# A change to a kernel

A Trainium2 kernel in raw Bass. Each change is traced through the code before it is run; then its result is given, and at the end why.

## The inputs

From the reference program:

~~~python
kernel_name = 'mk_adj_resnorm_d2_adj_r2_101dca'
_drawn_inputs = setup_inputs
def setup_inputs(seed: int=0):
    np.random.seed(seed)
    _w = jnp.asarray
    def _rec_inputs():
        import jax
        import jax.numpy as jnp
        _gk = jax.random.key(seed)
        x = -0.0003929 + 0.9999 * jax.random.normal(jax.random.fold_in(_gk, 1), (8, 1024, 256), jnp.float32)
        _a = jax.random.bernoulli(jax.random.fold_in(_gk, 2), 0.015625, (8, 1024, 1024))
        _a = jnp.logical_or(_a, jnp.swapaxes(_a, -1, -2))
        _a = jnp.logical_or(_a, jnp.eye(1024, dtype=bool))
        _af = _a.astype(jnp.float32)
        _af = _af * jax.random.uniform(jax.random.fold_in(_gk, 3), (8, 1024, 1024), jnp.float32, 0.05, 1)
        adj = _af
        return (x, adj)
    x, adj = _rec_inputs()
    def _L0_gnn_setup():
        import jax, jax.numpy as jnp
        import numpy as np
        EPS = 1e-06
        key = jax.random.key(seed)
        k1, k2, k3 = jax.random.split(key, 3)
        B, N, F, O = (8, 2048, 256, 256)
        x = jax.random.normal(k1, (B, N, F), dtype=jnp.float32)
        adj = jax.random.uniform(k2, (B, N, N), dtype=jnp.float32)
        W = jax.random.normal(k3, (O, 2 * F), dtype=jnp.float32) * (1.0 / np.sqrt(2 * F))
        return {'x': x, 'adj': adj, 'W': W}
    _L0_gnn_all = _L0_gnn_setup()
    _L0_gnn_in = {k: v for k, v in _L0_gnn_all.items() if k in ('W',)}
    del _L0_gnn_all
    def _L1_gnn_setup():
        import jax, jax.numpy as jnp
        import numpy as np
        N = 4096
        F = 256
        C = 256
        key = jax.random.key(seed)
        k1, k2, k3 = jax.random.split(key, 3)
        X = jax.random.normal(k1, (1, N, F), dtype=jnp.float32)
        A = jax.random.uniform(k2, (1, N, N), dtype=jnp.float32)
        kernel = jax.random.normal(k3, (F, C), dtype=jnp.float32) * (1.0 / np.sqrt(F))
        bias = jnp.zeros((C,), dtype=jnp.float32)
        return {'X': X, 'A': A, 'kernel': kernel, 'bias': bias}
    _L1_gnn_all = _L1_gnn_setup()
    _L1_gnn_in = {k: v for k, v in _L1_gnn_all.items() if k in ('kernel', 'bias')}
    del _L1_gnn_all
    return {'x': x, 'adj': adj, 'L0_gnn_W': _L0_gnn_in['W'], 'L1_gnn_kernel': _L1_gnn_in['kernel'], 'L1_gnn_bias': _L1_gnn_in['bias']}
def setup_inputs(seed=0):
    import zlib
    import numpy as np
    out = dict(_drawn_inputs(seed))
    spreads = {'L1_gnn_bias': (0.0, 0.1)}
    factors = {}
    for name, (base, spread) in spreads.items():
        noise = np.random.default_rng([zlib.crc32(name.encode()), seed]).standard_normal(out[name].shape)
        drawn = base * np.exp(spread * noise) if base else spread * noise
        out[name] = jnp.asarray(drawn.astype(out[name].dtype))
    for name, factor in factors.items():
        out[name] = (out[name] * factor).astype(out[name].dtype)
    return out
~~~

## The kernel

This version passes the check below.

~~~python
import concourse.bass as bass
from concourse import mybir
from contextlib import ExitStack
F32 = mybir.dt.float32
F32R = mybir.dt.float32r
ALU = mybir.AluOpType
ACT = mybir.ActivationFunctionType
P = 128
B, N, F = 8, 1024, 256
T = N // P
FT = F // P
H = 2
NH = N // H
TH = T // H
CH = 4
JC = T // CH
NB = 4
NR = 4
XP = 2
WARM = 14
LINE = 128
HALF = LINE // 8
PART = (slice(0, NH // 2), slice(NH // 2, NH))
DEG_EPS = 1e-6
LN_EPS = 1e-5
def gnn_two_layers(nc, adjT, adjN, x, xT, w, k, bias, out):
    ctx = ExitStack()
    with ctx:
        def sb(name, shape, dt=F32, align=32):
            return ctx.enter_context(nc.sbuf_tensor(name, shape, dt, align_bytes=align))
        def sem(name):
            return ctx.enter_context(nc.semaphore(name))
        raw = sb("adj_raw", [P, H, T, NH], F32, LINE)
        a_hi = sb("adj_hi", [P, H * T * NH], F32R, LINE)
        a_lo = sb("adj_lo", [P, H * T * NH], F32R, LINE)
        x_hi = sb("x_hi", [P, T, F], F32R, LINE)
        x_lo = sb("x_lo", [P, T, F], F32R, LINE)
        xt_hi = sb("xt_hi", [P, T, FT, P], F32R, LINE)
        xt_lo = sb("xt_lo", [P, T, FT, P], F32R, LINE)
        gath_hi = sb("gath_hi", [P, FT, N], F32R, LINE)
        gath_lo = sb("gath_lo", [P, FT, N], F32R, LINE)
        x1s_hi = sb("x1s_hi", [P, T, F], F32R, LINE)
        x1s_lo = sb("x1s_lo", [P, T, F], F32R, LINE)
        x_sb = sb("x_sb", [P, T, F])
        xt_raw = sb("xt_raw", [P, T, FT, P])
        x1 = sb("x1", [P, T, F])
        nat = sb("adj_nat", [P, NR, N])
        diag = sb("adj_diag", [P, T, P])
        pad = sb("pad", [P, HALF], F32, LINE)
        w_hi = sb("w_hi", [P, FT, 2 * F], F32R)
        w_lo = sb("w_lo", [P, FT, 2 * F], F32R)
        k_hi = sb("k_hi", [P, FT, F], F32R)
        k_lo = sb("k_lo", [P, FT, F], F32R)
        bias_sb = sb("bias_sb", [P, F])
        u1 = sb("u1", [P, 2, F])
        ident = sb("ident", [P, 1, P])
        deg = sb("deg", [P, T])
        deg_c = sb("deg_c", [P, TH])
        rdeg = sb("rdeg", [P, TH])
        stats = sb("stats", [P, TH, 6])
        smean = sb("smean", [P, TH])
        dmean = sb("dmean", [P, TH])
        dmean2 = sb("dmean2", [P, TH])
        cv = sb("cv", [P, TH])
        v = sb("rs_value", [P, 2 * TH])
        s = sb("rs_root", [P, 2 * TH])
        r = sb("rs_recip", [P, 2 * TH])
        c = sb("rs_corr", [P, 2 * TH])
        d = sb("rs_sum", [P, 2 * TH])
        dh = sb("dh", [P, H, 2 * TH])
        rstd1 = sb("rstd1", [P, TH])
        nb = sb("nb", [P, TH])
        w_raw = x1[:, 0:2 * FT, :].rearrange("p (f o) c -> p f (o c)", f=FT)
        k_raw = u1
        ring_a = ctx.enter_context(nc.psum_tensor("ring_a", [P, NB, 512], F32))
        ring_b = ctx.enter_context(nc.psum_tensor("ring_b", [P, NB, 512], F32))
        w_loaded, k_loaded, bias_loaded = sem("w_loaded"), sem("k_loaded"), sem("bias_loaded")
        xt0_loaded = [sem(f"xt0_loaded{i}") for i in range(XP)]
        xt_loaded = sem("xt_loaded")
        x_first_loaded = [sem(f"x_first_loaded{h}") for h in range(H)]
        raw_first_loaded = [sem(f"raw_first_loaded{i}") for i in range(CH)]
        x_loaded = [sem(f"x_loaded{h}") for h in range(H)]
        raw_loaded = [[sem(f"raw_loaded{h}{i}") for i in range(CH)] for h in range(H)]
        nat_loaded = [sem(f"nat_loaded{i}") for i in range(NR)]
        x1_free = [sem(f"x1_free{h}") for h in range(H)]
        warm_ready = sem("warm_ready")
        ident_zero, ident_done = sem("ident_zero"), sem("ident_done")
        w_hi_done, w_lo_done = sem("w_hi_done"), sem("w_lo_done")
        k_hi_done, k_lo_done = sem("k_hi_done"), sem("k_lo_done")
        x_first_hi, x_first_lo = sem("x_first_hi"), sem("x_first_lo")
        adj_first_hi, adj_first_lo = sem("adj_first_hi"), sem("adj_first_lo")
        x_hi_done, x_lo_done = sem("x_hi_done"), sem("x_lo_done")
        xt_hi_done, xt_lo_done = sem("xt_hi_done"), sem("xt_lo_done")
        adj_hi_done, adj_lo_done = sem("adj_hi_done"), sem("adj_lo_done")
        diag_ready = sem("diag_ready")
        diag_hi_done, diag_lo_done = sem("diag_hi_done"), sem("diag_lo_done")
        deg_done, deg_read = sem("deg_done"), sem("deg_read")
        deg_clamped, rdeg_done = sem("deg_clamped"), sem("rdeg_done")
        agg_done, agg_hi_done, agg_lo_done = sem("agg_done"), sem("agg_hi_done"), sem("agg_lo_done")
        proj0_done, proj0_scaled, proj0_read = sem("proj0_done"), sem("proj0_scaled"), sem("proj0_read")
        resid0_done = sem("resid0_done")
        stats_done = sem("stats_done")
        dmean_done, dmean2_done = sem("dmean_done"), sem("dmean2_done")
        var_ready = sem("var_ready")
        root_done = sem("root_done")
        recip_done, corr_done, sum_done = sem("recip_done"), sem("corr_done"), sem("sum_done")
        rstd_done, nb_done = sem("rstd_done"), sem("nb_done")
        x1_done = sem("x1_done")
        x1s_hi_done, x1s_lo_done = sem("x1s_hi_done"), sem("x1s_lo_done")
        g_done, g_hi_done, g_lo_done = sem("g_done"), sem("g_hi_done"), sem("g_lo_done")
        proj1_done, proj1_read = sem("proj1_done"), sem("proj1_read")
        resid1_done = sem("resid1_done")
        out_done = sem("out_done")
        last_out_done = sem("last_out_done")
        block = ctx.enter_context(nc.Block())
        def xt_pieces(t, first, end):
            return t[:, first * T // XP:end * T // XP, :, :].rearrange("p t f c -> p (t f c)")
        def xt_source(n, first, end):
            return xT[n, first:end].rearrange("q p m -> p q m")
        def xt_target(first, end):
            return xt_pieces(xt_raw, first, end).rearrange("p (q m) -> p q m", q=end - first)
        def x_half(t, h):
            return t[:, h * TH:(h + 1) * TH, :]
        def adj_block(t, h, j, i0, n):
            at = (h * T + j) * NH + i0
            return t[:, at:at + n]
        def adj_chunk(t, h, i):
            at = (h * T + i * JC) * NH
            return t[:, at:at + JC * NH]
        def raw_chunk(h, i):
            return raw[:, h, i * JC:(i + 1) * JC, :].rearrange("p j m -> p (j m)")
        def adj_diagonal(t, h):
            step = NH + P
            at = h * T * NH + h * TH * NH
            back = 0 if h == 0 else TH * step - TH * NH
            flat = t[:, at - back:at - back + TH * step]
            return flat.rearrange("p (q m) -> p q m", m=step)[:, :, back:back + P]
        def x_pair(t, i):
            return t[:, i * JC:(i + 1) * JC, :]
        def gath(t, n):
            h, f = n // FT, n % FT
            return t[:, f, h * NH:(h + 1) * NH]
        def last_g1(f, i):
            return ring_b[:, FT + f, 0:NH // 2] if i == 0 else ring_a[:, 2 + f, 0:NH // 2]
        def proj1_bank(t):
            return ring_a[:, t % NB, 0:F]
        def last_proj1_bank(t):
            return ring_a[:, t % NB, 0:F] if t % NB < 2 else ring_b[:, t % NB - 2, 0:F]
        @block.sync
        def _(sp):
            def load_adj(n, h, chunks=range(CH)):
                for i in chunks:
                    sp.dma_start(raw[:, h, i * JC:(i + 1) * JC, :],
                                 adjT[n, h, :, i * JC:(i + 1) * JC, :]).then_inc(raw_loaded[h][i], 16)
            def load_x(n, h):
                sp.dma_start(x_half(x_sb, h), x_half(x[n], h)).then_inc(x_loaded[h], 16)
            def load_rows(n, t):
                i = t % NR
                sp.dma_start(nat[:, i, :], adjN[n, :, t, :]).then_inc(nat_loaded[i], 16)
            def store(b, h):
                sp.wait_ge(out_done, b * H + h + 1)
                sp.dma_start(x_half(out[b], h), x_half(x1, h)).then_inc(x1_free[h], 16)
            for i in range(CH):
                loaded = x_first_loaded[i // 2] if i % 2 == 0 else x_loaded[i // 2]
                sp.dma_start(x_pair(x_sb, i), x_pair(x[0], i)).then_inc(loaded, 16)
                sp.dma_start(raw[:, 0, JC * i, :], adjT[0, 0, :, JC * i, :]).then_inc(raw_first_loaded[i], 16)
                sp.dma_start(raw[:, 0, JC * i + 1, :],
                             adjT[0, 0, :, JC * i + 1, :]).then_inc(raw_loaded[0][i], 16)
            sp.dma_start(w_raw, w).then_inc(w_loaded, 16)
            sp.dma_start(xt_target(0, 1), xt_source(0, 0, 1)).then_inc(xt0_loaded[0], 16)
            load_rows(0, 0)
            load_adj(0, 1)
            for t in range(1, NR):
                load_rows(0, t)
            sp.dma_start(xt_target(1, XP), xt_source(0, 1, XP)).then_inc(xt0_loaded[1], 16)
            sp.dma_start(k_raw[:], k).then_inc(k_loaded, 16)
            sp.dma_start(bias_sb[:], bias).then_inc(bias_loaded, 16)
            for t in range(NR, T):
                sp.wait_ge(deg_done, t - NR + 1)
                load_rows(0, t)
            def batch(b, more, first=False):
                for h in range(H):
                    sp.wait_ge(diag_ready, b * H + h + 1)
                    load_adj(b + 1, h)
                if first:
                    sp.wait_ge(xt_lo_done, XP)
                    sp.dma_start(xt_target(0, XP), xt_source(1, 0, XP)).then_inc(xt_loaded, 16)
                else:
                    store(b - 1, 1)
                for h in range(H):
                    sp.wait_ge(resid0_done, b * (T // 2) + TH // 2 * (h + 1))
                    load_x(b + 1, h)
                for t in range(NR):
                    sp.wait_ge(deg_done, b * T + NR + t + 1)
                    load_rows(b + 1, t)
                if more:
                    sp.wait_ge(xt_lo_done, b * XP + 2 * XP)
                    sp.dma_start(xt_target(0, XP), xt_source(b + 2, 0, XP)).then_inc(xt_loaded, 16)
                store(b, 0)
                for t in range(NR, T):
                    sp.wait_ge(deg_done, b * T + T + t - NR + 1)
                    load_rows(b + 1, t)
            batch(0, True, True)
            with sp.Fori(1, B - 2) as b:
                batch(b, True)
            batch(B - 2, False)
            store(B - 2, 1)
            store(B - 1, 0)
            for first, ready, n in ((T - 2, last_out_done, 1), (TH, out_done, B * H)):
                sp.wait_ge(ready, n)
                sp.dma_start(out[B - 1, :, first:first + 2, :],
                             x1[:, first:first + 2, :]).then_inc(x1_free[1], 16)
            for h in range(H):
                sp.wait_ge(x1_free[h], 16 * (B + 1 + h))
        @block.gpsimd
        def _(pool):
            nc.gpsimd.memset(ident[:], 0.0).then_inc(ident_zero, 1)
            pool.wait_ge(ident_zero, 1)
            nc.gpsimd.affine_select(out=ident[:, 0, :], in_=ident[:, 0, :], compare_op=ALU.not_equal,
                                    fill=1.0, base=0, pattern=[[-1, P]],
                                    channel_multiplier=1).then_inc(ident_done, 1)
        @block.scalar
        def _(act):
            def copy(o, i):
                return nc.scalar.activation(o, i, ACT.Copy)
            def split_adj(n, h, i):
                act.wait_ge(raw_loaded[h][i], 16 * (n + 1))
                copy(adj_chunk(a_hi, h, i), raw_chunk(h, i)).then_inc(adj_hi_done, 1)
            def split_x(n, h):
                act.wait_ge(x_loaded[h], 16 * (n + 1))
                copy(x_half(x_hi, h), x_half(x_sb, h)).then_inc(x_hi_done, 1)
            def split_xt(i):
                copy(xt_pieces(xt_hi, i, i + 1), xt_pieces(xt_raw, i, i + 1)).then_inc(xt_hi_done, 1)
            def degree(n, t):
                act.wait_ge(nat_loaded[t % NR], 16 * (n * (T // NR) + t // NR + 1))
                nc.scalar.activation(nat[:, t % NR, :], nat[:, t % NR, :], ACT.Copy,
                                     accum_out=deg[:, t:t + 1]).then_inc(deg_done, 1)
            def read_agg(b, n):
                act.wait_ge(agg_done, b * 4 + n + 1)
                copy(gath(gath_hi, n), ring_b[:, n, :]).then_inc(agg_hi_done, 1)
            def read_g(b, n):
                act.wait_ge(g_done, b * 4 + n + 1)
                copy(gath(gath_hi, n), ring_b[:, n, :]).then_inc(g_hi_done, 1)
            def read_last_g1(b, n, f, i):
                act.wait_ge(g_done, b * 4 + n + 1)
                copy(gath(gath_hi, FT + f)[:, PART[i]], last_g1(f, i)).then_inc(g_hi_done, 1)
            def root(b, step, m):
                act.wait_ge(var_ready, b * 4 + step + 1)
                nc.scalar.activation(s[:, 0:m], v[:, 0:m], ACT.Sqrt, scale=0.25).then_inc(root_done, 1)
            def scale_proj0(b, h, tiles=range(TH)):
                act.wait_ge(rdeg_done, b * H + h + 1)
                act.wait_ge(x1_free[h], 16 * (b + 1))
                for q in tiles:
                    t = h * TH + q
                    act.wait_ge(proj0_done, b * T + t + 1)
                    nc.scalar.activation(x1[:, t, :], ring_a[:, t % NB, F:2 * F], ACT.Copy,
                                         scale=rdeg[:, q:q + 1]).then_inc(proj0_scaled, 1)
            def norm0(b, h):
                act.wait_ge(nb_done, b * 4 + h + 1)
                def round_x1s(q):
                    t = h * TH + q
                    act.wait_ge(x1_done, b * T + t + 1)
                    nc.scalar.activation(x1s_hi[:, t, :], x1[:, t, :], ACT.Copy,
                                         scale=dh[:, h, q:q + 1]).then_inc(x1s_hi_done, 1)
                for q in range(TH):
                    t = h * TH + q
                    nc.scalar.activation(x1[:, t, :], x1[:, t, :], ACT.Identity,
                                         scale=dh[:, h, TH + q:TH + q + 1],
                                         bias=nb[:, q:q + 1]).then_inc(x1_done, 1)
                    if q > 0:
                        round_x1s(q - 1)
                round_x1s(TH - 1)
            def norm1(b, h, tiles=range(TH)):
                act.wait_ge(nb_done, b * 4 + H + h + 1)
                for q in tiles:
                    t = h * TH + q
                    last = nc.scalar.activation(x1[:, t, :], x1[:, t, :], ACT.Identity,
                                                scale=rstd1[:, q:q + 1], bias=nb[:, q:q + 1])
                last.then_inc(out_done, 1)
            def diagonal(b, h):
                act.wait_ge(agg_done, b * 4 + FT * (h + 1))
                act.wait_ge(diag_ready, b * H + h + 1)
                copy(adj_diagonal(a_hi, h), diag[:, h * TH:(h + 1) * TH, :]).then_inc(diag_hi_done, 1)
            def batch(b, more, first=False):
                if first:
                    scale_proj0(b, 0)
                    act.wait_ge(xt0_loaded[1], 16)
                    split_xt(1)
                    read_agg(b, 2)
                    act.wait_ge(k_loaded, 16)
                    copy(k_hi[:], k_raw[:]).then_inc(k_hi_done, 1)
                    for t in range(NR, T - 1):
                        degree(b, t)
                    read_agg(b, 3)
                else:
                    scale_proj0(b, 0, [0])
                    degree(b, T - 2)
                    scale_proj0(b, 0, [1])
                    degree(b, T - 1)
                    scale_proj0(b, 0, [2, 3])
                    norm1(b - 1, 1)
                    read_agg(b, 2)
                root(b, 0, 2 * TH)
                if first:
                    degree(b, T - 1)
                else:
                    read_agg(b, 3)
                norm0(b, 0)
                scale_proj0(b, 1)
                diagonal(b, 1)
                root(b, 1, 2 * TH)
                norm0(b, 1)
                if not more:
                    finish(b)
                    return
                for h in range(H):
                    act.wait_ge(agg_done, b * 4 + 4)
                    split_x(b + 1, h)
                act.wait_ge(xt_loaded, 16 * (b + 1))
                act.wait_ge(proj0_done, b * T + T)
                for i in range(XP):
                    split_xt(i)
                read_g(b, 0)
                read_g(b, 1)
                split_adj(b + 1, 0, 0)
                split_adj(b + 1, 0, 1)
                read_g(b, 2)
                split_adj(b + 1, 0, 2)
                split_adj(b + 1, 0, 3)
                read_g(b, 3)
                split_adj(b + 1, 1, 0)
                root(b, 2, TH)
                for i in range(1, CH):
                    split_adj(b + 1, 1, i)
                norm1(b, 0)
                act.wait_ge(deg_read, b * H + H)
                for t in range(NR):
                    degree(b + 1, t)
                read_agg(b + 1, 0)
                read_agg(b + 1, 1)
                diagonal(b + 1, 0)
                for t in range(NR, T - 2):
                    degree(b + 1, t)
                root(b, 3, TH)
            def finish(b):
                read_g(b, 0)
                read_g(b, 1)
                read_last_g1(b, 2, 0, 0)
                read_last_g1(b, 3, 1, 0)
                read_last_g1(b, 4, 0, 1)
                root(b, 2, TH)
                read_last_g1(b, 5, 1, 1)
                norm1(b, 0)
                root(b, 3, TH)
                norm1(b, 1, range(TH // 2))
            nc.scalar.preload_act_table(ACT.Sqrt)
            for i in range(CH):
                act.wait_ge(x_first_loaded[i // 2] if i % 2 == 0 else x_loaded[i // 2], 16)
                copy(x_pair(x_hi, i), x_pair(x_sb, i)).then_inc(x_first_hi if i % 2 == 0 else x_hi_done, 1)
                act.wait_ge(raw_first_loaded[i], 16)
                copy(adj_block(a_hi, 0, JC * i, 0, NH), raw[:, 0, JC * i, :]).then_inc(adj_first_hi, 1)
                act.wait_ge(raw_loaded[0][i], 16)
                copy(adj_block(a_hi, 0, JC * i + 1, 0, NH), raw[:, 0, JC * i + 1, :]).then_inc(adj_hi_done, 1)
            act.wait_ge(w_loaded, 16)
            copy(w_hi[:], w_raw).then_inc(w_hi_done, 1)
            act.wait_ge(xt0_loaded[0], 16)
            split_xt(0)
            for n in range(FT):
                read_agg(0, n)
            degree(0, 0)
            for i in range(CH):
                split_adj(0, 1, i)
            diagonal(0, 0)
            for t in range(1, NR):
                degree(0, t)
            batch(0, True, True)
            with act.Fori(1, B - 1) as b:
                batch(b, True)
            batch(B - 1, False)
        @block.vector
        def _(dve):
            def minus(o, a, hi):
                return nc.vector.tensor_tensor(o, a, hi.bitcast(F32), ALU.subtract)
            def split_adj(n, h, i):
                dve.wait_ge(adj_hi_done, n * H * CH + h * CH + i + 1)
                minus(adj_chunk(a_lo, h, i), raw_chunk(h, i), adj_chunk(a_hi, h, i)).then_inc(adj_lo_done, 1)
            def add_identity(h):
                flat = raw[:, :, :, :].rearrange("p h j m -> p (h j m)")
                nc.vector.tensor_tensor(diag[:, h * TH:(h + 1) * TH, :], adj_diagonal(flat, h),
                                        ident[:, :, :].to_broadcast([P, TH, P]),
                                        ALU.add).then_inc(diag_ready, 1)
            def split_x(n, h):
                dve.wait_ge(x_hi_done, n * H + h + 1)
                minus(x_half(x_lo, h), x_half(x_sb, h), x_half(x_hi, h)).then_inc(x_lo_done, 1)
            def split_xt(n, i):
                dve.wait_ge(xt_hi_done, n * XP + i + 1)
                minus(xt_pieces(xt_lo, i, i + 1), xt_pieces(xt_raw, i, i + 1),
                      xt_pieces(xt_hi, i, i + 1)).then_inc(xt_lo_done, 1)
            def read_agg(b, n):
                dve.wait_ge(agg_hi_done, b * 4 + n + 1)
                minus(gath(gath_lo, n), ring_b[:, n, :], gath(gath_hi, n)).then_inc(agg_lo_done, 1)
            def read_g(b, n):
                dve.wait_ge(g_hi_done, b * 4 + n + 1)
                minus(gath(gath_lo, n), ring_b[:, n, :], gath(gath_hi, n)).then_inc(g_lo_done, 1)
            def read_last_g1(b, n, f, i):
                dve.wait_ge(g_hi_done, b * 4 + n + 1)
                minus(gath(gath_lo, FT + f)[:, PART[i]], last_g1(f, i),
                      gath(gath_hi, FT + f)[:, PART[i]]).then_inc(g_lo_done, 1)
            def inverse_degrees(b, h):
                half = b * H + h + 1
                dve.wait_ge(deg_done, b * T + TH * (h + 1))
                nc.vector.tensor_scalar(deg_c[:], deg[:, h * TH:(h + 1) * TH], DEG_EPS, None,
                                        ALU.max).then_inc(deg_clamped, 1)
                nc.vector.tensor_scalar(v[:, 0:TH], deg[:, h * TH:(h + 1) * TH], 1.0, None,
                                        ALU.add).then_inc(deg_read, 1)
                dve.wait_ge(deg_clamped, half)
                nc.vector.reciprocal(rdeg[:], deg_c[:]).then_inc(rdeg_done, 1)
            def add_layer0(b, h, pairs=range(0, TH, 2)):
                for q in pairs:
                    t = h * TH + q
                    for o in range(2):
                        dve.wait_ge(proj0_scaled, b * T + t + o + 1)
                        nc.vector.tensor_tensor(x1[:, t + o, :], ring_a[:, (t + o) % NB, 0:F],
                                                x1[:, t + o, :], ALU.add).then_inc(proj0_read, 1)
                    dve.wait_ge(proj0_read, b * T + t + 2)
                    nc.vector.scalar_tensor_tensor(
                        x1[:, t:t + 2, :], x1[:, t:t + 2, :], 0.0, x_sb[:, t:t + 2, :],
                        ALU.max, ALU.add).then_inc(resid0_done, 1)
                    dve.wait_ge(resid0_done, b * (T // 2) + t // 2 + 1)
                    for o in range(2):
                        last = nc.vector.bn_stats(stats[:, q + o, :], x1[:, t + o, :])
                    if q == TH - 2:
                        last.then_inc(stats_done, 1)
            def add_pair(b, h, q, bank=proj1_bank):
                t = h * TH + q
                for o in range(2):
                    dve.wait_ge(proj1_done, b * T + t + o + 1)
                    nc.vector.scalar_tensor_tensor(
                        u1[:, o, :], bank(t + o), dh[:, h, q + o:q + o + 1],
                        bias_sb[:], ALU.mult, ALU.add).then_inc(proj1_read, 1)
                dve.wait_ge(proj1_read, b * T + t + 2 + T)
                nc.vector.scalar_tensor_tensor(
                    x1[:, t:t + 2, :], u1[:, :, :], 0.0, x1[:, t:t + 2, :],
                    ALU.max, ALU.add).then_inc(resid1_done, 1)
            def stats_pair(b, h, q):
                t = h * TH + q
                dve.wait_ge(resid1_done, b * (T // 2) + t // 2 + 1)
                for o in range(2):
                    last = nc.vector.bn_stats(stats[:, q + o, :], x1[:, t + o, :])
                if q == TH - 2:
                    last.then_inc(stats_done, 1)
            def add_layer1(b, h):
                for q in range(0, TH, 2):
                    add_pair(b, h, q)
                    stats_pair(b, h, q)
            def variances(b, step, at):
                n = b * 4 + step + 1
                even_mean, even_cv, odd_mean, odd_cv = (stats[:, :, i] for i in (1, 2, 4, 5))
                dve.wait_ge(stats_done, n)
                nc.vector.tensor_tensor(dmean[:], even_mean, odd_mean, ALU.subtract).then_inc(dmean_done, 1)
                nc.vector.tensor_tensor(smean[:], even_mean, odd_mean, ALU.add)
                nc.vector.scalar_tensor_tensor(cv[:], even_cv, F * LN_EPS, odd_cv, ALU.add, ALU.add)
                dve.wait_ge(dmean_done, n)
                nc.vector.scalar_tensor_tensor(dmean2[:], dmean[:], 0.25, dmean[:],
                                               ALU.mult, ALU.mult).then_inc(dmean2_done, 1)
                dve.wait_ge(dmean2_done, n)
                nc.vector.scalar_tensor_tensor(v[:, at:at + TH], cv[:], 1.0 / F, dmean2[:],
                                               ALU.mult, ALU.add).then_inc(var_ready, 1)
            def inverse_roots(b, step, m, o, std):
                n = b * 4 + step + 1
                dve.wait_ge(root_done, n)
                nc.vector.reciprocal(r[:, 0:m], s[:, 0:m]).then_inc(recip_done, 1)
                dve.wait_ge(recip_done, n)
                nc.vector.scalar_tensor_tensor(c[:, 0:m], v[:, 0:m], 0.25, r[:, 0:m],
                                               ALU.mult, ALU.mult).then_inc(corr_done, 1)
                dve.wait_ge(corr_done, n)
                nc.vector.tensor_tensor(d[:, 0:m], s[:, 0:m], c[:, 0:m], ALU.add).then_inc(sum_done, 1)
                dve.wait_ge(sum_done, n)
                nc.vector.reciprocal(o, d[:, 0:m]).then_inc(rstd_done, 1)
                dve.wait_ge(rstd_done, n)
                nc.vector.scalar_tensor_tensor(nb[:], smean[:], -0.5, std,
                                               ALU.mult, ALU.mult).then_inc(nb_done, 1)
            def lower_x1s(b, h, tiles=range(TH)):
                for q in tiles:
                    t = h * TH + q
                    dve.wait_ge(x1s_hi_done, b * T + t + 1)
                    nc.vector.scalar_tensor_tensor(
                        x1s_lo[:, t, :], x1[:, t, :], dh[:, h, q:q + 1],
                        x1s_hi[:, t, :].bitcast(F32), ALU.mult, ALU.subtract).then_inc(x1s_lo_done, 1)
            def diagonal(b, h):
                dve.wait_ge(diag_hi_done, b * H + h + 1)
                minus(adj_diagonal(a_lo, h), diag[:, h * TH:(h + 1) * TH, :],
                      adj_diagonal(a_hi, h)).then_inc(diag_lo_done, 1)
            def batch(b, more, first=False):
                inverse_degrees(b, 0)
                if first:
                    add_layer0(b, 0, [0])
                    split_xt(0, 1)
                    read_agg(b, 2)
                    add_layer0(b, 0, [2])
                else:
                    add_layer0(b, 0)
                variances(b, 0, TH)
                read_agg(b, 3 if first else 2)
                inverse_roots(b, 0, 2 * TH, dh[:, 0, :], dh[:, 0, TH:2 * TH])
                if not first:
                    read_agg(b, 3)
                lower_x1s(b, 0)
                inverse_degrees(b, 1)
                add_layer0(b, 1)
                variances(b, 1, TH)
                inverse_roots(b, 1, 2 * TH, dh[:, 1, :], dh[:, 1, TH:2 * TH])
                lower_x1s(b, 1)
                diagonal(b, 1)
                if first:
                    dve.wait_ge(k_hi_done, 1)
                    minus(k_lo[:], k_raw[:], k_hi[:]).then_inc(k_lo_done, 1)
                    dve.wait_ge(bias_loaded, 16)
                if not more:
                    finish(b)
                    return
                for h in range(H):
                    split_x(b + 1, h)
                for i in range(XP):
                    split_xt(b + 1, i)
                read_g(b, 0)
                read_g(b, 1)
                split_adj(b + 1, 0, 0)
                split_adj(b + 1, 0, 1)
                read_g(b, 2)
                split_adj(b + 1, 0, 2)
                split_adj(b + 1, 0, 3)
                add_identity(0)
                add_layer1(b, 0)
                read_g(b, 3)
                variances(b, 2, 0)
                split_adj(b + 1, 1, 0)
                inverse_roots(b, 2, TH, rstd1[:], rstd1[:])
                for i in range(1, CH):
                    split_adj(b + 1, 1, i)
                add_identity(1)
                add_layer1(b, 1)
                variances(b, 3, 0)
                read_agg(b + 1, 0)
                read_agg(b + 1, 1)
                inverse_roots(b, 3, TH, rstd1[:], rstd1[:])
                diagonal(b + 1, 0)
            def finish(b):
                read_g(b, 0)
                read_g(b, 1)
                read_last_g1(b, 2, 0, 0)
                add_pair(b, 0, 0, last_proj1_bank)
                stats_pair(b, 0, 0)
                add_pair(b, 0, 2, last_proj1_bank)
                read_last_g1(b, 3, 1, 0)
                stats_pair(b, 0, 2)
                variances(b, 2, 0)
                read_last_g1(b, 4, 0, 1)
                inverse_roots(b, 2, TH, rstd1[:], rstd1[:])
                read_last_g1(b, 5, 1, 1)
                for q in range(0, TH, 2):
                    add_pair(b, 1, q, last_proj1_bank)
                    stats_pair(b, 1, q)
                variances(b, 3, 0)
                inverse_roots(b, 3, TH, rstd1[:], rstd1[:])
                dve.wait_ge(nb_done, b * 4 + 4)
                for q in range(TH // 2, TH):
                    last = nc.vector.tensor_scalar(x1[:, TH + q, :], x1[:, TH + q, :],
                                                   rstd1[:, q:q + 1], nb[:, q:q + 1],
                                                   ALU.mult, ALU.add)
                last.then_inc(last_out_done, 1)
            nc.vector.memset(x1s_hi[:, 0, :].bitcast(F32), 1.0).then_inc(warm_ready, 1)
            nc.vector.memset(rdeg[:], 0.0).then_inc(proj1_read, T)
            nc.vector.memset(stats[:], 0.0).then_inc(x1_free[0], 16)
            nc.vector.memset(nb[:], 0.0).then_inc(x1_free[1], 16)
            for i in range(CH):
                dve.wait_ge(x_first_hi if i % 2 == 0 else x_hi_done, i // 2 + 1)
                minus(x_pair(x_lo, i), x_pair(x_sb, i),
                      x_pair(x_hi, i)).then_inc(x_first_lo if i % 2 == 0 else x_lo_done, 1)
                dve.wait_ge(adj_first_hi, i + 1)
                minus(adj_block(a_lo, 0, JC * i, 0, NH), raw[:, 0, JC * i, :],
                      adj_block(a_hi, 0, JC * i, 0, NH)).then_inc(adj_first_lo, 1)
                dve.wait_ge(adj_hi_done, i + 1)
                minus(adj_block(a_lo, 0, JC * i + 1, 0, NH), raw[:, 0, JC * i + 1, :],
                      adj_block(a_hi, 0, JC * i + 1, 0, NH)).then_inc(adj_lo_done, 1)
            dve.wait_ge(ident_done, 1)
            add_identity(0)
            dve.wait_ge(w_hi_done, 1)
            minus(w_lo[:], w_raw, w_hi[:]).then_inc(w_lo_done, 1)
            split_xt(0, 0)
            for n in range(FT):
                read_agg(0, n)
            for i in range(CH):
                split_adj(0, 1, i)
            diagonal(0, 0)
            add_identity(1)
            batch(0, True, True)
            with dve.Fori(1, B - 1) as b:
                batch(b, True)
            batch(B - 1, False)
        @block.tensor
        def _(pe):
            def product(o, parts, first=True, final=True):
                for i, (lhi, llo, rhi, rlo) in enumerate(parts):
                    last_part = final and i == len(parts) - 1
                    nc.tensor.matmul(o, lhi, rhi, start=(first and i == 0), stop=False)
                    nc.tensor.matmul(o, lhi, rlo, start=False, stop=False)
                    last = nc.tensor.matmul(o, llo, rhi, start=False, stop=last_part)
                return last
            def spread(o, hi, lo, h, f, j, rows=slice(0, NH)):
                cols = slice(f * P, (f + 1) * P)
                i0, n = rows.start, rows.stop - rows.start
                return product(o, [(hi[:, j, cols], lo[:, j, cols], adj_block(a_hi, h, j, i0, n),
                                    adj_block(a_lo, h, j, i0, n))], j == 0, j == T - 1)
            def gather_first(b, sources):
                for j in sources:
                    if j % JC == 0:
                        pe.wait_ge(adj_lo_done, b * H * CH + j // JC + 1)
                    if j % TH == 0:
                        pe.wait_ge(x_lo_done, b * H + j // TH + 1)
                    for f in range(FT):
                        last = spread(ring_b[:, f, :], x_hi, x_lo, 0, f, j)
                        if j == T - 1:
                            last.then_inc(agg_done, 1)
            def gather_start():
                pe.wait_ge(warm_ready, 1)
                for _ in range(WARM):
                    nc.tensor.matmul(ring_a[:, 0, 0:F], x1s_hi[:, 0, 0:P], x1s_hi[:, 0, :],
                                     start=True, stop=True)
                pe.wait_ge(x_first_hi, 1)
                pe.wait_ge(adj_first_hi, 1)
                for f in range(FT):
                    nc.tensor.matmul(ring_b[:, f, :], x_hi[:, 0, f * P:(f + 1) * P],
                                     adj_block(a_hi, 0, 0, 0, NH), start=True, stop=False)
                pe.wait_ge(x_first_lo, 1)
                for f in range(FT):
                    nc.tensor.matmul(ring_b[:, f, :], x_lo[:, 0, f * P:(f + 1) * P],
                                     adj_block(a_hi, 0, 0, 0, NH), start=False, stop=False)
                pe.wait_ge(adj_first_lo, 1)
                for f in range(FT):
                    nc.tensor.matmul(ring_b[:, f, :], x_hi[:, 0, f * P:(f + 1) * P],
                                     adj_block(a_lo, 0, 0, 0, NH), start=False, stop=False)
                for j in range(1, T):
                    pe.wait_ge(adj_first_lo if j % JC == 0 else adj_lo_done, j // JC + 1)
                    if j % JC == 0:
                        pe.wait_ge(x_first_lo if j % TH == 0 else x_lo_done, j // TH + 1)
                    for f in range(FT):
                        last = spread(ring_b[:, f, :], x_hi, x_lo, 0, f, j)
                        if j == T - 1:
                            last.then_inc(agg_done, 1)
            def gather_second(b, f):
                for j in range(T):
                    if f == 0 and j % JC == 0:
                        pe.wait_ge(adj_lo_done, b * H * CH + CH + j // JC + 1)
                    last = spread(ring_b[:, FT + f, :], x_hi, x_lo, 1, f, j)
                last.then_inc(agg_done, 1)
            def project_x(t):
                product(ring_a[:, t % NB, 0:F],
                        [(xt_hi[:, t, f, :], xt_lo[:, t, f, :], w_hi[:, f, 0:F], w_lo[:, f, 0:F])
                         for f in range(FT)])
            def project_gathered(t):
                cols = slice(t * P, (t + 1) * P)
                product(ring_a[:, t % NB, F:2 * F],
                        [(gath_hi[:, f, cols], gath_lo[:, f, cols], w_hi[:, f, F:2 * F], w_lo[:, f, F:2 * F])
                         for f in range(FT)]).then_inc(proj0_done, 1)
            def propagate(b, h, f, sources):
                for j in sources:
                    if h == 0 and f == 0:
                        pe.wait_ge(x1s_lo_done, b * T + j + 1)
                    last = spread(ring_b[:, FT * h + f, :], x1s_hi, x1s_lo, h, f, j)
                if sources[-1] == T - 1:
                    last.then_inc(g_done, 1)
            def propagate_last(f, i, sources):
                for j in sources:
                    last = spread(last_g1(f, i), x1s_hi, x1s_lo, 1, f, j, PART[i])
                if sources[-1] == T - 1:
                    last.then_inc(g_done, 1)
            def project1(t, bank=proj1_bank):
                cols = slice(t * P, (t + 1) * P)
                product(bank(t), [(gath_hi[:, f, cols], gath_lo[:, f, cols], k_hi[:, f, :], k_lo[:, f, :])
                                  for f in range(FT)]).then_inc(proj1_done, 1)
            def batch(b, more, first=False):
                if first:
                    pe.wait_ge(w_lo_done, 1)
                    pe.wait_ge(xt_lo_done, 1)
                    for t in range(TH):
                        project_x(t)
                    pe.wait_ge(agg_lo_done, 2)
                    for t in range(TH):
                        project_gathered(t)
                    gather_second(b, 0)
                else:
                    gather_second(b, 0)
                    pe.wait_ge(xt_lo_done, b * XP + 1)
                    pe.wait_ge(agg_lo_done, b * 4 + 2)
                    for t in range(TH):
                        pe.wait_ge(proj1_read, b * T + TH + t + 1)
                        project_x(t)
                        project_gathered(t)
                gather_second(b, 1)
                pe.wait_ge(xt_lo_done, b * XP + 2)
                for t in range(TH, T):
                    pe.wait_ge(proj0_read, b * T + t - TH + 1)
                    project_x(t)
                pe.wait_ge(agg_lo_done, b * 4 + 4)
                for t in range(TH, T):
                    project_gathered(t)
                pe.wait_ge(diag_lo_done, b * H + 1)
                if not more:
                    finish(b)
                    return
                for h in range(H):
                    for f in range(FT):
                        propagate(b, h, f, range(TH))
                for f in range(FT):
                    propagate(b, 0, f, range(TH, T))
                pe.wait_ge(diag_lo_done, b * H + 2)
                propagate(b, 1, 0, range(TH, T))
                pe.wait_ge(k_lo_done, 1)
                pe.wait_ge(g_lo_done, b * 4 + 2)
                for t in range(TH):
                    pe.wait_ge(proj0_read, b * T + TH + t + 1)
                    project1(t)
                propagate(b, 1, 1, range(TH, T))
                gather_first(b + 1, range(TH))
                pe.wait_ge(g_lo_done, b * 4 + 4)
                for t in range(TH, T):
                    pe.wait_ge(proj1_read, b * T + t - TH + 1 + T)
                    project1(t)
                gather_first(b + 1, range(TH, T))
            def finish(b):
                for f in range(FT):
                    propagate(b, 0, f, range(TH))
                for f in range(FT):
                    propagate_last(f, 0, range(TH))
                pe.wait_ge(proj0_read, b * T + T)
                for f in range(FT):
                    propagate_last(f, 1, range(TH))
                for f in range(FT):
                    propagate(b, 0, f, range(TH, T))
                pe.wait_ge(diag_lo_done, b * H + 2)
                propagate_last(0, 0, range(TH, T))
                pe.wait_ge(g_lo_done, b * 4 + 2)
                for t in range(TH):
                    project1(t, last_proj1_bank)
                propagate_last(1, 0, range(TH, T))
                for f in range(FT):
                    propagate_last(f, 1, range(TH, T))
                for i in range(2):
                    pe.wait_ge(g_lo_done, b * 4 + 4 + 2 * i)
                    for t in range(TH + 2 * i, TH + 2 * i + 2):
                        pe.wait_ge(proj1_read, b * T + t - TH + 1 + T)
                        project1(t, last_proj1_bank)
            gather_start()
            batch(0, True, True)
            with pe.Fori(1, B - 1) as b:
                batch(b, True)
            batch(B - 1, False)
def kernel(x, adj, L0_gnn_W, L1_gnn_kernel, L1_gnn_bias):
    import numpy as np
    import concourse.bacc as bacc
    from concourse.bass_utils import run_bass_kernel_spmd
    x, adj, w, k, bias = (np.asarray(a) for a in (x, adj, L0_gnn_W, L1_gnn_kernel, L1_gnn_bias))
    arrays = {
        "adjT": adj.reshape(B, H, NH, T, P).transpose(0, 1, 4, 3, 2),
        "adjN": adj.reshape(B, T, P, N).transpose(0, 2, 1, 3),
        "x": x.reshape(B, T, P, F).transpose(0, 2, 1, 3),
        "xT": x.reshape(B, XP, T // XP, P, FT, P).transpose(0, 1, 5, 2, 4, 3).reshape(B, XP, P, T // XP * FT * P),
        "w": w.reshape(F, 2, FT, P).transpose(3, 2, 1, 0).reshape(P, FT, 2 * F),
        "k": k.reshape(FT, P, F).transpose(1, 0, 2),
        "bias": np.broadcast_to(bias, (P, F)),
    }
    arrays = {name: np.ascontiguousarray(a) for name, a in arrays.items()}
    nc = bacc.Bacc("TRN2", target_bir_lowering=False, num_devices=1, dynamic_dma_scratch_size=1024)
    ins = [nc.dram_tensor(name, a.shape, F32, kind="ExternalInput").ap() for name, a in arrays.items()]
    out = nc.dram_tensor("out", (B, P, T, F), F32, kind="ExternalOutput").ap()
    gnn_two_layers(nc, *ins, out)
    result = run_bass_kernel_spmd(nc, [arrays], core_ids=[0]).results[0]["out"]
    return result.transpose(0, 2, 1, 3).reshape(B, N, F)
~~~

## The check

Each version is built for the chip and then run in the instruction-level simulator with its race detector on. The run must end, and the outputs must be finite and agree with the reference within bounds. A version can fail by a data race, a semaphore race, a deadlock, NaN or inf, wrong values, a read of memory that it has not written, or a refusal by the build. The simulator fills memory that was never written with NaN and refuses most reads of bytes that still belong to an earlier tile.

## Change 1, to the kernel above

~~~diff
--- before.py
+++ after.py
@@ -70,6 +70,8 @@
         dh = sb("dh", [P, H, 2 * TH])
         rstd1 = sb("rstd1", [P, TH])
         nb = sb("nb", [P, TH])
+        moments = sb("moments", [P, TH, 2])
+        u_last = nat[:, 0, :].rearrange("p (q c) -> p q c", q=TH)
         w_raw = x1[:, 0:2 * FT, :].rearrange("p (f o) c -> p f (o c)", f=FT)
         k_raw = u1
         ring_a = ctx.enter_context(nc.psum_tensor("ring_a", [P, NB, 512], F32))
@@ -112,6 +114,8 @@
         resid1_done = sem("resid1_done")
         out_done = sem("out_done")
         last_out_done = sem("last_out_done")
+        last_stats_done, last_moments_done = sem("last_stats_done"), sem("last_moments_done")
+        relu_done = sem("relu_done")
         block = ctx.enter_context(nc.Block())
         def xt_pieces(t, first, end):
             return t[:, first * T // XP:end * T // XP, :, :].rearrange("p t f c -> p (t f c)")
@@ -206,10 +210,8 @@
             batch(B - 2, False)
             store(B - 2, 1)
             store(B - 1, 0)
-            for first, ready, n in ((T - 2, last_out_done, 1), (TH, out_done, B * H)):
-                sp.wait_ge(ready, n)
-                sp.dma_start(out[B - 1, :, first:first + 2, :],
-                             x1[:, first:first + 2, :]).then_inc(x1_free[1], 16)
+            sp.wait_ge(last_out_done, 1)
+            sp.dma_start(out[B - 1, :, T - 2:T, :], x1[:, T - 2:T, :]).then_inc(x1_free[1], 16)
             for h in range(H):
                 sp.wait_ge(x1_free[h], 16 * (B + 1 + h))
         @block.gpsimd
@@ -219,6 +221,11 @@
             nc.gpsimd.affine_select(out=ident[:, 0, :], in_=ident[:, 0, :], compare_op=ALU.not_equal,
                                     fill=1.0, base=0, pattern=[[-1, P]],
                                     channel_multiplier=1).then_inc(ident_done, 1)
+            for t in range(0, T - 2, 2):
+                q = t % TH
+                pool.wait_ge(relu_done, t // 2 + 1)
+                nc.gpsimd.tensor_tensor(x1[:, t:t + 2, :], u_last[:, q:q + 2, :], x1[:, t:t + 2, :],
+                                        ALU.add).then_inc(resid1_done, 1)
         @block.scalar
         def _(act):
             def copy(o, i):
@@ -270,13 +277,18 @@
                     if q > 0:
                         round_x1s(q - 1)
                 round_x1s(TH - 1)
-            def norm1(b, h, tiles=range(TH)):
+            def relu_last(b, t):
+                q = t % TH
+                act.wait_ge(proj1_read, b * T + t + 2 + T)
+                nc.scalar.activation(u_last[:, q:q + 2, :], u_last[:, q:q + 2, :], ACT.Relu).then_inc(relu_done, 1)
+            def norm1(b, h, tiles=range(TH), final=True):
                 act.wait_ge(nb_done, b * 4 + H + h + 1)
                 for q in tiles:
                     t = h * TH + q
                     last = nc.scalar.activation(x1[:, t, :], x1[:, t, :], ACT.Identity,
                                                 scale=rstd1[:, q:q + 1], bias=nb[:, q:q + 1])
-                last.then_inc(out_done, 1)
+                if final:
+                    last.then_inc(out_done, 1)
             def diagonal(b, h):
                 act.wait_ge(agg_done, b * 4 + FT * (h + 1))
                 act.wait_ge(diag_ready, b * H + h + 1)
@@ -346,13 +358,19 @@
                 read_g(b, 0)
                 read_g(b, 1)
                 read_last_g1(b, 2, 0, 0)
+                relu_last(b, 0)
+                relu_last(b, 2)
                 read_last_g1(b, 3, 1, 0)
                 read_last_g1(b, 4, 0, 1)
                 root(b, 2, TH)
                 read_last_g1(b, 5, 1, 1)
-                norm1(b, 0)
+                norm1(b, 0, range(0, 2), False)
+                relu_last(b, 4)
+                norm1(b, 0, range(2, TH))
                 root(b, 3, TH)
                 norm1(b, 1, range(TH // 2))
+                act.wait_ge(out_done, B * H)
+                act.dma_start(out[B - 1, :, TH:TH + 2, :], x1[:, TH:TH + 2, :]).then_inc(x1_free[1], 16)
             nc.scalar.preload_act_table(ACT.Sqrt)
             for i in range(CH):
                 act.wait_ge(x_first_loaded[i // 2] if i % 2 == 0 else x_loaded[i // 2], 16)
@@ -442,6 +460,21 @@
                 nc.vector.scalar_tensor_tensor(
                     x1[:, t:t + 2, :], u1[:, :, :], 0.0, x1[:, t:t + 2, :],
                     ALU.max, ALU.add).then_inc(resid1_done, 1)
+            def add_last(b, h, q):
+                t = h * TH + q
+                for o in range(2):
+                    dve.wait_ge(proj1_done, b * T + t + o + 1)
+                    nc.vector.scalar_tensor_tensor(
+                        u_last[:, q + o, :], last_proj1_bank(t + o), dh[:, h, q + o:q + o + 1],
+                        bias_sb[:], ALU.mult, ALU.add).then_inc(proj1_read, 1)
+            def last_moments(b, q):
+                t = TH + q
+                dve.wait_ge(resid1_done, b * (T // 2) + t // 2 + 1)
+                for o in range(2):
+                    nc.vector.bn_stats(stats[:, q + o, :], x1[:, t + o, :]).then_inc(last_stats_done, 1)
+                for o in range(2):
+                    dve.wait_ge(last_stats_done, q + o + 1)
+                    nc.vector.bn_aggr(moments[:, q + o, :], stats[:, q + o, :]).then_inc(last_moments_done, 1)
             def stats_pair(b, h, q):
                 t = h * TH + q
                 dve.wait_ge(resid1_done, b * (T // 2) + t // 2 + 1)
@@ -466,7 +499,7 @@
                 dve.wait_ge(dmean2_done, n)
                 nc.vector.scalar_tensor_tensor(v[:, at:at + TH], cv[:], 1.0 / F, dmean2[:],
                                                ALU.mult, ALU.add).then_inc(var_ready, 1)
-            def inverse_roots(b, step, m, o, std):
+            def root_steps(b, step, m, o):
                 n = b * 4 + step + 1
                 dve.wait_ge(root_done, n)
                 nc.vector.reciprocal(r[:, 0:m], s[:, 0:m]).then_inc(recip_done, 1)
@@ -477,6 +510,9 @@
                 nc.vector.tensor_tensor(d[:, 0:m], s[:, 0:m], c[:, 0:m], ALU.add).then_inc(sum_done, 1)
                 dve.wait_ge(sum_done, n)
                 nc.vector.reciprocal(o, d[:, 0:m]).then_inc(rstd_done, 1)
+            def inverse_roots(b, step, m, o, std):
+                n = b * 4 + step + 1
+                root_steps(b, step, m, o)
                 dve.wait_ge(rstd_done, n)
                 nc.vector.scalar_tensor_tensor(nb[:], smean[:], -0.5, std,
                                                ALU.mult, ALU.mult).then_inc(nb_done, 1)
@@ -549,9 +585,9 @@
                 read_g(b, 0)
                 read_g(b, 1)
                 read_last_g1(b, 2, 0, 0)
-                add_pair(b, 0, 0, last_proj1_bank)
+                add_last(b, 0, 0)
+                add_last(b, 0, 2)
                 stats_pair(b, 0, 0)
-                add_pair(b, 0, 2, last_proj1_bank)
                 read_last_g1(b, 3, 1, 0)
                 stats_pair(b, 0, 2)
                 variances(b, 2, 0)
@@ -559,15 +595,22 @@
                 inverse_roots(b, 2, TH, rstd1[:], rstd1[:])
                 read_last_g1(b, 5, 1, 1)
                 for q in range(0, TH, 2):
-                    add_pair(b, 1, q, last_proj1_bank)
-                    stats_pair(b, 1, q)
-                variances(b, 3, 0)
-                inverse_roots(b, 3, TH, rstd1[:], rstd1[:])
-                dve.wait_ge(nb_done, b * 4 + 4)
+                    add_last(b, 1, q)
+                dve.wait_ge(proj1_read, b * T + T + T)
+                nc.vector.scalar_tensor_tensor(x1[:, T - 2:T, :], u_last[:, TH - 2:TH, :], 0.0, x1[:, T - 2:T, :],
+                                               ALU.max, ALU.add).then_inc(resid1_done, 1)
+                for q in range(0, TH, 2):
+                    last_moments(b, q)
+                dve.wait_ge(last_moments_done, TH)
+                nc.vector.tensor_scalar(v[:, 0:TH], moments[:, :, 1], LN_EPS, None, ALU.add).then_inc(var_ready, 1)
+                root_steps(b, 3, TH, rstd1[:])
+                dve.wait_ge(rstd_done, b * 4 + 4)
+                nc.vector.scalar_tensor_tensor(nb[:, 0:TH // 2], moments[:, 0:TH // 2, 0], -1.0, rstd1[:, 0:TH // 2],
+                                               ALU.mult, ALU.mult).then_inc(nb_done, 1)
                 for q in range(TH // 2, TH):
                     last = nc.vector.tensor_scalar(x1[:, TH + q, :], x1[:, TH + q, :],
-                                                   rstd1[:, q:q + 1], nb[:, q:q + 1],
-                                                   ALU.mult, ALU.add)
+                                                   moments[:, q, 0:1], rstd1[:, q:q + 1],
+                                                   ALU.subtract, ALU.mult)
                 last.then_inc(last_out_done, 1)
             nc.vector.memset(x1s_hi[:, 0, :].bitcast(F32), 1.0).then_inc(warm_ready, 1)
             nc.vector.memset(rdeg[:], 0.0).then_inc(proj1_read, T)
~~~

### Trace

1. Hunks in order.
 - SBUF: `moments` [P,4,2] is new; `u_last` is a view of `nat[:, 0, :]` as 4 x 256.
 - Semaphores: `last_stats_done`, `last_moments_done`, `relu_done` are new.
 - SP: the final store of tiles 4 and 5 goes away; the store of tiles 6 and 7 stays.
 - GpSimd: three adds for t = 0, 2, 4 into `x1`, each incrementing `resid1_done`.
 - ACT: `relu_last`, a `final` flag in `norm1`, a reordered `finish`, and a DMA of tiles 4 and 5.
 - DVE: `add_last`, `last_moments`, `inverse_roots` split into `root_steps` plus the `nb` step, and a new second half in `finish`.
 - PE: unchanged.

2. Does `u_last` overlap live rows of `nat`? Slot 0 holds row tiles t = 0 and 4. The last load into it is `load_rows(7, 4)`, awaited by `degree(7, 4)`. `inverse_degrees(7, 1)` on DVE waits `deg_done` >= 64, which covers every degree pass of batch 7. `add_last` follows it on DVE. Neither SP nor ACT uses slot 0 afterwards for rows. The view is 4*256 = 1024 columns, exactly N. Every later `u_last` read follows `proj1_read`, so the bytes are written under it first. Closed.

3. First half, b = 7. `add_last(7,0,0)` takes `proj1_read` from 64 to 66 (8 initial plus 56 from seven batches). ACT waits 7*8+0+2+8 = 66, applies Relu, and `relu_done` becomes 1. GpSimd waits 1, adds into `x1[:, 0:2]`, and `resid1_done` goes from 28 to 29. `stats_pair(7,0,0)` waits 29. For t = 2 the numbers are 68, 2 and 30. No DVE increment of `resid1_done` stands between these: DVE's last one in the loop made 28, and DVE waited for it. Both waits have only one way to be met.

4. Can the first half deadlock? DVE waits on GpSimd at 29, GpSimd on ACT's Relu, ACT on DVE's `add_last`, which precedes the wait. The projections of tiles 0 to 3 need `g_lo_done` >= 30, given by `read_g` 0 and 1. `g_done` 31 for `read_last_g1(2)` comes from `propagate_last(0,0)`, issued by PE before those projections. No cycle.

5. ACT second part: `norm1(b, 0, range(0, 2), False)` waits `nb_done` 31, then `relu_last(7,4)` waits `proj1_read` 70. DVE reaches 70 after `add_last(7,1,0)`, which needs the projections of tiles 4 and 5. PE gates those on `g_lo_done` 32 and `proj1_read` 65 and 66, all available. `read_last_g1(5)` on ACT precedes both. No cycle. `norm1(..., range(2, TH))` then raises `out_done` to 15, which `store(B-1, 0)` awaits.

6. Second half on DVE. The loop calls `add_last(7,1,0)` and `add_last(7,1,2)`, leaving `proj1_read` at 72. DVE waits 72, its own increments, then adds into `x1[:, 6:8]` with `.then_inc(resid1_done, 1)`. Before this, `resid1_done` is 30 for certain, because `stats_pair(b,0,2)` waited for it. GpSimd's t = 4 increment is still pending or just done. Is the DVE increment ordered after it? DVE waits on nothing from `relu_done` or from GpSimd between `proj1_read` 70 and this instruction. So the two increments, GpSimd's t = 4 and DVE's t = 6, are unordered.

7. Who consumes them? `last_moments(b, 0)` has t = 4 and waits `b * (T // 2) + t // 2 + 1` = 28+2+1 = 31. From 30, either increment gives 31. If DVE's comes first, `bn_stats(stats[:, 0, :], x1[:, 4, :])` starts while GpSimd may not have written `x1[:, 4:6]`. The intended meaning, that tile pair 4 is complete, is not what 31 guarantees.

8. Does some other line still protect it? `last_moments(b, 2)` waits 32, which needs both, but comes after the two `bn_stats` of tiles 4 and 5. PE's gate for tiles 6 and 7 is `proj1_read` 67 and 68 plus `g_lo_done` 34, neither of which involves Relu or GpSimd. ACT may even be in `norm1(b,0,range(0,2))` when DVE reaches its own add. Nothing closes the suspicion. The timing also makes it practical: after 70, DVE has two 256-element operations and one 512-element add, while the other chain has a Relu of 512 elements and a two-input GpSimd add, which the Trainium skill's GPSIMD reference puts at about 2.6 cycles per element at 1.2 GHz, over 1 us for 512.

9. The remaining places. `v` is overwritten after `root_done` 31 was waited for. `rstd1` and `nb` are rewritten only after `root_done` 32, and ACT issues that root after both parts of `norm1(b,0)`. `last_stats_done` runs 1 to 4 and `last_moments_done` 1 to 4, each awaited before use. `moments[:, :, 1]` plus `LN_EPS` is the variance term; s = sqrt(v/4) and v/4 times 1/s sum to sqrt(v), so `rstd1` is right. `(x - mean) * rstd` matches the layer norm, and its two pointer scalars are both fp32 and so have the same dtype, as the Trainium skill's VectorE page requires of two scalars.

10. GpSimd operands are all SBUF, so its lack of a PSUM path is not touched. `x1_free[1]` ends at 16 + 7*16 + 2*16 = 160 = 16*(8+2), and the last SP wait needs all of it, so the two DMAs from ACT and SP cannot be confused. The ACT DMA waits `out_done` 16 before reading tiles 4 and 5.

11. Forecast: build and batches 0 to 6 should be unaffected. In batch 7 the wait for `resid1_done` 31 can be met by either the GpSimd or the DVE increment. That ambiguity exists on every schedule; the possible early read of `x1[:, 4:6]` is its consequence. A semaphore race is the expected report, with the data race on `x1` next in line.

Verdict before the run: it fails with a semaphore race (chance of passing: 4 in 100).

### Result

The version failed with a semaphore race.

~~~text
SemaphoreRace: DVE (I-1554) waits for semaphore $177 resid1_done >= 31, which can be met by Pool (I-330) (incremented it to 31) and also by DVE (I-1552) (incremented it to 32): on hardware the wait may pass after either.
~~~

## Trying a fix

Steps 6 and 7 found this: the wait for `resid1_done` >= 31 is `last_moments(7, 0)`, Pool's increment to 31 is the add of tiles 4 and 5, and the DVE increment is the add into `x1[:, T - 2:T, :]`. DVE's add needs its own semaphore.

~~~diff
--- before.py
+++ after.py
@@ -116,5 +116,5 @@
         last_out_done = sem("last_out_done")
         last_stats_done, last_moments_done = sem("last_stats_done"), sem("last_moments_done")
-        relu_done = sem("relu_done")
+        relu_done, last_resid_done = sem("relu_done"), sem("last_resid_done")
         block = ctx.enter_context(nc.Block())
         def xt_pieces(t, first, end):
@@ -470,5 +470,8 @@
             def last_moments(b, q):
                 t = TH + q
-                dve.wait_ge(resid1_done, b * (T // 2) + t // 2 + 1)
+                if q < TH - 2:
+                    dve.wait_ge(resid1_done, b * (T // 2) + t // 2 + 1)
+                else:
+                    dve.wait_ge(last_resid_done, 1)
                 for o in range(2):
                     nc.vector.bn_stats(stats[:, q + o, :], x1[:, t + o, :]).then_inc(last_stats_done, 1)
@@ -599,5 +602,5 @@
                 dve.wait_ge(proj1_read, b * T + T + T)
                 nc.vector.scalar_tensor_tensor(x1[:, T - 2:T, :], u_last[:, TH - 2:TH, :], 0.0, x1[:, T - 2:T, :],
-                                               ALU.max, ALU.add).then_inc(resid1_done, 1)
+                                               ALU.max, ALU.add).then_inc(last_resid_done, 1)
                 for q in range(0, TH, 2):
                     last_moments(b, q)
~~~

In batch 7 only GpSimd now raises `resid1_done`, from 28 to 31, so 31 means that tiles 4 and 5 are written. Tiles 6 and 7 have `last_resid_done`, raised once, and DVE's add may still run beside GpSimd's. One more semaphore is a small risk. The larger one is a later fault in `bn_aggr` or the last DMAs, which the first report may have hidden; their recounted waits hold. Chance of passing: 86 in 100.

The patched version passed the check.

The run confirms that the check passes once the two producers have separate semaphores; the patched version was not run on a chip. The patch cures the fault: 31 now follows GpSimd's third add, and tiles 6 and 7 have their own count. It adds no wait between DVE's add and GpSimd's, so that overlap stays, and nothing of the change is given up. A separate semaphore is not the only remedy: a wait for `resid1_done` >= 31 before DVE's add would also have ordered its increment, but would have taken that overlap away.

## Why change 1 failed

For a wait for at least a count, an increment that the wait did not count is safe when it is ordered after the wait, or after the increments that the wait counted. DVE's add for tiles 6 and 7 had neither order: its `proj1_read` wait does not cover GpSimd's third add. The Trainium skill's architecture page says that engines run in parallel and synchronise only through semaphores, so a chip could take wrong statistics; that order is not run.

In the first kernel DVE alone incremented `resid1_done`, and waited for each count before its next increment.

The trace in hindsight. The forecast was right, and steps 6 and 7 decided it.
Step 6 says "`resid1_done` is 30 for certain"; the earlier wait proves at least 30, and in the failing run Pool had made it 31 before DVE's increment.
Step 8 says of PE's gates "neither of which involves Relu or GpSimd". `g_lo_done` 34 does: DVE's `read_last_g1(b, 5, 1, 1)` follows `stats_pair(b, 0, 2)`, which waits for GpSimd's 30. The t = 4 pair stays uncovered, so the finding stands.
Step 8's list of DVE's work after 70 leaves out the `proj1_done` waits for tiles 6 and 7 in `add_last(7, 1, 2)`. The finding rests on the missing order and not on that estimate.
The patched version's pass settles the check's view of the `u_last` reuse, the ACT store and the moments arithmetic.

To carry over. When part of a semaphore's increments moves to another engine, list every remaining producer. For each wait for at least a count, an increment that it does not count is safe when it is ordered after the wait, or after the increments that it counts; otherwise one cure is to add a wait that makes one of these orders, another to give that producer its own semaphore.
